# A change to a kernel

A Trainium2 kernel in Tile. Each change is traced through the code before it is run; then its result is given, and at the end why.

## The inputs

From the reference program:

~~~python
kernel_name = 'mk_conv_preact_d4_conv_nhwc128_e787d1'
~~~

The reference program's inputs, by name, type and shape:

~~~text
x: float32 [2, 128, 128, 128]
L0_conv_Wq: float32 [128, 128]
L0_conv_bq: float32 [128]
L0_conv_Wk: float32 [128, 128]
L0_conv_bk: float32 [128]
L0_conv_Wv: float32 [128, 128]
L0_conv_bv: float32 [128]
L0_conv_Wp: float32 [128, 128]
L0_conv_bp: float32 [128]
L0_conv_bias_table: float32 [2209, 4]
L1_conv_w1: float32 [128, 128, 16, 2]
L1_conv_w2: float32 [128, 128, 16, 2]
L1_conv_ff_w0: float32 [128, 512]
L1_conv_ff_b0: float32 [512]
L1_conv_ff_w1: float32 [512, 128]
L1_conv_ff_b1: float32 [128]
L1_conv_ln_g: float32 [128]
L1_conv_ln_b: float32 [128]
L2_conv_Wf: float32 [128, 128]
L2_conv_bf: float32 [128]
L2_conv_Wi: float32 [128, 128]
L2_conv_bi: float32 [128]
L2_conv_Wd: float32 [128, 128]
L2_conv_bd: float32 [128]
L2_conv_A_real: float32 [64, 7, 7]
L2_conv_A_imag: float32 [64, 7, 7]
L2_conv_B_real: float32 [64, 7, 7]
L2_conv_B_imag: float32 [64, 7, 7]
L3_conv_W_in: float32 [512, 128]
L3_conv_conv_w: float32 [256, 1, 3, 3]
L3_conv_conv_b: float32 [256]
L3_conv_x_proj_w: float32 [4, 40, 256]
L3_conv_dt_proj_w: float32 [4, 256, 8]
L3_conv_dt_proj_b: float32 [4, 256]
L3_conv_A_logs: float32 [1024, 16]
L3_conv_Ds: float32 [1024]
L3_conv_ln_w: float32 [256]
L3_conv_ln_b: float32 [256]
L3_conv_W_out: float32 [128, 256]
~~~

## The kernel

This version passes the check below. Parts that the changes do not touch are left out, as marked.

~~~python
import math
from contextlib import ExitStack, contextmanager
import numpy as np
import concourse.bass as bass
import concourse.tile as tile
from concourse import mybir
F32 = mybir.dt.float32
AF = mybir.ActivationFunctionType
ALU = mybir.AluOpType
PSUM = bass.MemoryType.PSUM
DRAM = bass.MemoryType.DRAM
P = 128
NB = 2
C = 128
HW = 128
NTOK = HW * HW
# ... lines 17 to 20 left out
class Consts:
    def __init__(self, ctx, tc, ins):
        nc = tc.nc
        pool = ctx.enter_context(tc.tile_pool(name="consts", bufs=1))
        self.ident = pool.tile([P, P], F32, name="ident")
        nc.sync.dma_start(self.ident, ins["c_ident"])
# ... lines 27 to 32 left out
def rsqrt_of(nc, out, in_, eps, mhalf):
    nc.gpsimd.tensor_scalar(out, in_, eps, None, ALU.add)
    nc.gpsimd.tensor_tensor(out, out, mhalf, ALU.pow)
def group_affine(tc, cs, small, psum, stats, scale, shift, tag, ps_tag="gn_ps"):
    nc = tc.nc
    mv = small.tile([P, 2], F32, name=f"gn_mv_{tag}", tag="gn_mv")
    nc.vector.bn_aggr(mv, stats)
    gm = psum.tile([P, 512], F32, name=f"gn_m_{tag}", tag=ps_tag)
    nc.tensor.matmul(gm[:, 0:1], cs.group, mv[:, 0:1], start=True, stop=True)
    mean = small.tile([P, 1], F32, name=f"gn_mean_{tag}", tag="gn_mean")
    nc.vector.tensor_copy(mean, gm[:, 0:1])
    dev = small.tile([P, 1], F32, name=f"gn_dev_{tag}", tag="gn_dev")
    nc.vector.tensor_tensor(dev, mv[:, 0:1], mean, ALU.subtract)
    var = small.tile([P, 1], F32, name=f"gn_var_{tag}", tag="gn_var")
    nc.vector.scalar_tensor_tensor(var, dev, dev, mv[:, 1:2], ALU.mult, ALU.add)
    gv = psum.tile([P, 512], F32, name=f"gn_v_{tag}", tag=ps_tag)
    nc.tensor.matmul(gv[:, 0:1], cs.group, var, start=True, stop=True)
    gvar = small.tile([P, 1], F32, name=f"gn_gv_{tag}", tag="gn_gv")
# ... lines 51 to 56 stand in the diff
    HP = HW + 2 * HS
    NW = HW // WS
    qscale = HD ** -0.5
# ... lines 60 to 70 stand in the diff
        wt = {}
        for k in ("q", "k", "v", "p"):
            wt[k] = w.tile([P, P], F32, name=f"w{k}T")
            nc.sync.dma_start(wt[k], ins[f"w{k}T"])
        bcol = {}
        for k in ("q", "k", "v"):
            bcol[k] = w.tile([P, 1], F32, name=f"b{k}col")
            nc.sync.dma_start(bcol[k], cols_of(ins[f"L0_conv_b{k}"], P))
        bias = w.tile([P, 2, NH, 1024], F32, name="relbias")
        tab = ins["table_rev"]
        for qt in range(2):
            for h in range(NH):
                for r in range(4):
                    ry = HS + 4 * qt + r
                    src = bass.AP(
                        tab.tensor,
                        tab.offset + h * tab.shape[1] + 736 - 31 - 47 * ry,
# ... lines 88 to 94 stand in the diff
        nc.vector.tensor_copy(bvx, bcol["v"].to_broadcast([P, P]))
        bprow = w.tile([P, P], F32, name="bprow")
        nc.sync.dma_start(bprow, rows_of(ins["L0_conv_bp"], P))
        rowps = ps_m.tile([P, 512], F32, name="rowps", tag="misc")
        nc.tensor.matmul(rowps[:, 0:P], bvx, wt["p"], start=True, stop=True)
        rowb = w.tile([P, P], F32, name="rowb")
# ... lines 101 to 110 stand in the diff
                )
# ... lines 112 to 259 stand in the diff
    with ExitStack() as ctx:
        pool = lambda name, bufs, **kw: ctx.enter_context(tc.tile_pool(name=name, bufs=bufs, **kw))
        w = pool("l1_w", 1)
        gtp = pool("l1_gt", 1)
        small = pool("l1_small", 2)
        d48 = w.tile([P, 48], F32, name="d48")
        nc.sync.dma_start(d48, ins["c_dft"])
        bd = w.tile([P, 512], F32, name="bd")
        nc.sync.dma_start(bd, ins["c_idft"])
        wsp = []
        for d in range(2):
            t = w.tile([P, 4096], F32, name=f"wsp{d}")
            nc.scalar.dma_start(t, ins[f"L1_conv_w{d + 1}"].rearrange("i o k r -> i (o k r)"))
            wsp.append(t.rearrange("i (o k r) -> i o k r", k=NM, r=2))
# ... lines 274 to 283 left out
        sc = w.tile([P, NB], F32, name="sc1")
        sh = w.tile([P, NB], F32, name="sh1")
        with tc.tile_pool(name="l1_gn_ps", bufs=1, space=PSUM) as gps:
            for b in range(NB):
                group_affine(tc, cs, small, gps, stats1[b], sc[:, b : b + 1], sh[:, b : b + 1], f"l1_{b}")
        sh0 = w.tile([P, NB], F32, name="sh1m0")
        nc.vector.tensor_scalar(sh0, sh, math.sqrt(HW), None, ALU.mult)
        for b in range(NB):
            gts = []
            with tc.tile_pool(name=f"l1_x_{b}", bufs=3) as xpool, \
                 tc.tile_pool(name=f"l1_f_{b}", bufs=2) as fpool, \
                 tc.tile_pool(name=f"l1_psa_{b}", bufs=2, space=PSUM) as psa:
                for d in range(2):
                    f = fpool.tile([P, 48, HW], F32, name=f"f_{b}_{d}", tag="f")
                    for blk in range(8):
                        n0 = blk * 16
                        xl = xpool.tile([P, 16, C], F32, name=f"xd_{b}_{d}_{blk}", tag="xd")
                        if d == 0:
                            nc.sync.dma_start(xl, x1[b, n0 : n0 + 16].rearrange("h w c -> w h c"))
                        else:
                            nc.sync.dma_start(xl, x1[b, :, n0 : n0 + 16, :])
                        for g in range(2):
                            fps = psa.tile([P, 8, 48], F32, name=f"fps_{b}_{d}_{blk}_{g}", tag="fps")
                            for j in range(8):
                                nc.tensor.matmul(
                                    fps[:, j, :], xl[:, 8 * g + j, :], d48, start=True, stop=True
                                )
                            n1 = n0 + 8 * g
                            nc.scalar.activation(
                                f[:, :, n1 : n1 + 8].rearrange("c k n -> c n k"), fps,
                                AF.Copy, scale=sc[:, b : b + 1],
                            )
                    nc.vector.tensor_scalar(f[:, 0, :], f[:, 0, :], sh0[:, b : b + 1], None, ALU.add)
                    gm = fpool.tile([P, HW, NCOMP], F32, name=f"gm_{b}_{d}", tag="gm")
                    for k in range(NM):
                        wr, wi = wsp[d][:, :, k, 0], wsp[d][:, :, k, 1]
                        fr, fi, nfi = f[:, k, :], f[:, NM + k, :], f[:, 2 * NM + k, :]
                        mps = psa.tile([P, 2, HW], F32, name=f"mps_{b}_{d}_{k}", tag="mps")
# ... lines 322 to 329 left out
                    for g in range(8):
                        tps = psa.tile([P, 4, P], F32, name=f"gtp_{b}_{d}_{g}", tag="gtps")
                        for j in range(4):
                            n0 = 4 * (4 * g + j)
                            nc.tensor.transpose(
                                tps[:, j, :], gm[:, n0 : n0 + 4, :].rearrange("o n k -> o (n k)"), cs.ident
                            )
                        if g % 2:
                            nc.vector.tensor_copy(gt[:, 4 * g : 4 * g + 4, :], tps)
                        else:
                            nc.scalar.copy(gt[:, 4 * g : 4 * g + 4, :], tps)
                    gts.append(gt)
            with tc.tile_pool(name=f"l1_acc_{b}", bufs=1) as accp, \
                 tc.tile_pool(name=f"l1_m_{b}", bufs=2) as mp, \
                 tc.tile_pool(name=f"l1_psb_{b}", bufs=2, space=PSUM) as psb, \
                 tc.tile_pool(name=f"l1_psc_{b}", bufs=1, space=PSUM) as psc:
                acc = accp.tile([P, HW, HW], F32, name=f"acc_{b}")
                for d in (1, 0):
                    for g in range(32):
                        ips = psb.tile([P, 4, HW], F32, name=f"ips_{b}_{d}_{g}", tag="ips")
# ... lines 350 to 352 left out
                        if d == 1:
                            nc.scalar.copy(
                                acc[:, :, 4 * g : 4 * g + 4].rearrange("o h w -> o w h"), ips
                            )
                        else:
                            part = acc[:, 4 * g : 4 * g + 4, :]
                            nc.vector.tensor_tensor(part, part, ips, ALU.add)
                for tb in range(32):
# ... lines 361 to 364 left out
                    src = acc[:, 4 * tb : 4 * tb + 4, :].rearrange("o h w -> o (h w)")
                    for j in range(4):
                        hps = psb.tile([P, 512], F32, name=f"hps_{t}_{j}", tag="hps")
                        nc.tensor.matmul(hps, fw0[:, j * P : (j + 1) * P], src, start=True, stop=True)
                        nc.scalar.activation(h1[:, j, :], hps, AF.Relu, bias=fb0[:, j : j + 1])
                    ops = psb.tile([P, 4, C], F32, name=f"ops1_{t}", tag="ops1")
                    for r in range(4):
                        for j in range(4):
                            nc.tensor.matmul(
                                ops[:, r, :], h1[:, j, r * P : (r + 1) * P], fw1[:, j, :],
# ... lines 375 to 378 left out
                    nc.vector.tensor_tensor(h2, ops, wide(rows["ff_b1"]), ALU.add)
                    st = mp.tile([P, 4, 6], F32, name=f"st1_{t}", tag="st1")
                    mv = mp.tile([P, 4, 2], F32, name=f"mv1_{t}", tag="mv1")
                    for r in range(4):
                        nc.vector.bn_stats(st[:, r, :], h2[:, r, :])
# ... lines 384 to 393 left out
                    xo = mp.tile([P, 4, C], F32, name=f"xo1_{t}", tag="xo1")
                    nc.vector.tensor_tensor(xo, h2, xr, ALU.add)
                    nc.sync.dma_start(x2[b, 4 * tb : 4 * tb + 4].rearrange("r w c -> w r c"), xo)
                    xps = psc.tile([P, 4, P], F32, name=f"xps1_{t}", tag="xps1")
# ... lines 398 to 400 left out
def layer2(tc, cs, ins, x2, x3, stats2, stats3):
    nc = tc.nc
    R = 4
    HC = C // 2
    with ExitStack() as ctx:
        pool = lambda name, bufs, **kw: ctx.enter_context(tc.tile_pool(name=name, bufs=bufs, **kw))
        w = pool("l2_w", 1)
        two = pool("l2_two", 2)
        ps_g = pool("l2_ps_g", 2, space=PSUM)
        ps_t = pool("l2_ps_t", 2, space=PSUM)
# ... lines 411 to 436 left out
        for b in range(NB):
            sc = two.tile([P, 1], F32, name=f"sc2_{b}", tag="sc2")
            sh = two.tile([P, 1], F32, name=f"sh2_{b}", tag="sh2")
# ... lines 440 to 451 left out
        for it in range(HW // R):
# ... lines 453 to 456 left out
            xl = full("xl")
# ... lines 458 to 467 left out
                aps = ps_t.tile([P, 2, 2 * C], F32, name=f"aps_{it}_{g}", tag="tps")
# ... lines 469 to 476 left out
            rec = two.tile([P, R, HC], F32, name=f"rec2_{it}", tag="rec2")
# ... lines 478 to 483 left out
            for g in range(2):
                tps = ps_t.tile([P, 4, P], F32, name=f"tps2_{it}_{g}", tag="tps")
# ... lines 486 to 514 left out
            nc.vector.scalar_tensor_tensor(de, de, 0.0, v, ALU.max, ALU.add)
# ... lines 516 to 523 left out
            nc.vector.tensor_tensor(v[:, :, hi], t1[:, :, hi], t2[:, :, hi], ALU.add)
# ... lines 525 to 530 left out
            for step in range(4):
# ... lines 532 to 534 left out
                nc.vector.tensor_tensor(t1, t1, t2, ALU.add)
                if step < 3:
# ... lines 537 to 539 left out
                    nc.gpsimd.tensor_tensor(tr, dm[:, :, lo], dm[:, :, hi], ALU.add)
                    both = lambda a: a.unsqueeze(2).to_broadcast([P, G, 2, HC])
                    half = lambda a: a.rearrange("p g (r c) -> p g r c", r=2)
                    nc.scalar.activation(dm, dm, AF.Square)
                    nc.vector.tensor_tensor(half(dm), half(dm), both(bc), ALU.add)
                    nc.vector.tensor_tensor(half(om), half(om), both(tr), ALU.mult)
                nc.vector.tensor_tensor(v, v, t1, ALU.add)
            xo = full("xo")
            nc.vector.tensor_tensor(xo, xl, v, ALU.add)
            for b in range(NB):
                nc.sync.dma_start(
                    x3[b, u0 : u0 + R].rearrange("r w c -> w r c"), xo[:, b * R : (b + 1) * R, :]
                )
                xps = ps_x.tile([P, 4, P], F32, name=f"xps2_{it}_{b}", tag="xps2")
                for r in range(R):
                    nc.tensor.transpose(xps[:, r, :], xo[:, b * R + r, :], cs.ident)
                nc.vector.bn_stats(stats3[b][:, it, :], xps.rearrange("p a b -> p (a b)"))
def layer3_conv(tc, cs, ins, x3, xs, xst, sc, sh):
    nc = tc.nc
    with ExitStack() as ctx:
        pool = lambda name, bufs, **kw: ctx.enter_context(tc.tile_pool(name=name, bufs=bufs, **kw))
        w = pool("l3a_w", 1)
        one = pool("l3a_one", 1)
        two = pool("l3a_two", 2)
        ps_t = pool("l3a_ps_t", 2, space=PSUM)
        ps_c = pool("l3a_ps_c", 4, space=PSUM)
# ... lines 566 to 572 left out
        for b in range(NB):
            for hg in range(4):
# ... lines 575 to 582 left out
                end = min(32 * hg + 33, HW)
                while r < end:
                    n = min(4, end - r)
                    xl = two.tile([P, 4, C], F32, name=f"x3l_{b}_{hg}_{r}", tag="x3l")
                    nc.sync.dma_start(xl[:, 0:n, :], x3[b, r : r + n].rearrange("r w c -> w r c"))
                    tps = ps_t.tile([P, 4, P], F32, name=f"x3t_{b}_{hg}_{r}", tag="x3t")
                    for j in range(n):
                        nc.tensor.transpose(tps[:, j, :], xl[:, j, :], cs.ident)
                    p0 = r - 32 * hg + 1
                    nc.vector.tensor_scalar(
                        xpad[:, p0 : p0 + n, 1:129], tps[:, 0:n, :],
                        sc[:, b : b + 1], sh[:, b : b + 1], ALU.mult, ALU.add,
                    )
                    r += n
                xw = two.tile([P, 2, 4, 32, 32], F32, name=f"xw_{b}_{hg}", tag="xw")
                for g in range(8):
                    for e in range(2):
                        cps = ps_c.tile([P, 4, HW], F32, name=f"cps_{b}_{hg}_{g}_{e}", tag="cps")
                        for tap in range(9):
                            dy, dx = tap // 3, tap % 3
                            nc.tensor.matmul(
                                cps, cw[:, tap, e * P : (e + 1) * P],
                                xpad[:, 4 * g + dy : 4 * g + dy + 4, dx : dx + HW],
                                start=(tap == 0), stop=(tap == 8),
                            )
                        for r in range(4):
                            nc.scalar.activation(
                                xw[:, e, :, 4 * g + r, :],
                                cps[:, r, :].rearrange("p (g w) -> p g w", w=32),
                                AF.Silu, bias=cb[:, e : e + 1],
                            )
                xv = one.tile([P, 2, 4, 32, 32], F32, name=f"xv_{b}_{hg}", tag="xv")
                for wg in range(4):
                    t = f"{b}_{hg}_{wg}"
                    for e in range(2):
                        nc.gpsimd.tensor_copy(
                            xv[:, e, wg], xw[:, e, wg].rearrange("p h w -> p w h")
                        )
                        nc.sync.dma_start(
                            xs[0, b, hg, wg, :, e, :], xw[:, e, wg].rearrange("p h w -> p (h w)")
# ... lines 623 to 625 left out
                        )
                    xt = two.tile([P, 8, 256], F32, name=f"xt_{t}", tag="xt")
                    for g in range(4):
                        tps = ps_t.tile([P, 2, 2, P], F32, name=f"xtps_{t}_{g}", tag="x3t")
                        for j in range(2):
                            for e in range(2):
                                h0 = 4 * (2 * g + j)
                                nc.tensor.transpose(
                                    tps[:, j, e, :],
                                    xw[:, e, wg, h0 : h0 + 4, :].rearrange("p h w -> p (h w)"),
                                    cs.ident,
                                )
                        nc.vector.tensor_copy(
# ... lines 639 to 663 stand in the diff
    with ExitStack() as ctx:
        pool = lambda name, bufs, **kw: ctx.enter_context(tc.tile_pool(name=name, bufs=bufs, **kw))
        w = pool("l3b_w", 1)
        one = pool("l3b_one", 1)
        two = pool("l3b_two", 2)
        three = pool("l3b_three", 3)
        four = pool("l3b_four", 4)
        ps_u = pool("l3b_ps_u", 3, space=PSUM)
        ps_y = pool("l3b_ps_y", 1, space=PSUM)
        ps_m = pool("l3b_ps_m", 3, space=PSUM)
        dr = pool("l3b_dr", 3, space=DRAM)
        tc.keep_in_program_order(
            nc.scalar.preload_act_table_set("natural_log_exp_and_others")
# ... lines 677 to 685 left out
        for i in range(2):
# ... lines 687 to 689 left out
            xds.append(t)
        dsk = w.tile([P, 2, 2, 2], F32, name="dsk")
        nc.sync.dma_start(dsk.rearrange("p a b c -> p (a b c)"), cols_of(ins["L3_conv_Ds"], 1024))
        nc.vector.tensor_tensor(dsk[:, 0], dsk[:, 0], dsk[:, 1], ALU.add)
        na = w.tile([P, 4, 32], F32, name="na")
        nc.sync.dma_start(na, ins["A_logs_t"])
        nc.scalar.activation(na, na, AF.Exp)
        nc.vector.tensor_scalar(na, na, -1.0, None, ALU.mult)
        parts = [
            (b, order + 2 * back, s, sub)
            for b in range(NB)
# ... lines 701 to 706 left out
        held = {}
# ... lines 708 to 712 left out
        def load_x(i):
# ... lines 714 to 717 left out
            held[i] = {"xc": xc}
        def load_u(i):
            b, k, s, sub = parts[i]
            _, (hg, wg) = place(i)
            ut = one.tile([P, 4, 256], F32, name=f"ut_{tag_of(i)}", tag="ut")
            px = xst[b, hg, wg]
            if k % 2:
                cols = px.rearrange("(h t w) d -> w h t d", h=32, w=4)
                for w4 in range(4):
                    nc.sync.dma_start(
                        ut[32 * w4 : 32 * w4 + 32], cols[w4, :, 4 * sub : 4 * sub + 4, :]
# ... lines 729 to 733 left out
            held[i]["ut"] = ut
        def project(i):
            k = parts[i][1]
            v = held[i]
            xps = ps_m.tile([P, T], F32, name=f"xdps_{tag_of(i)}", tag="misc")
            for e in range(2):
                nc.tensor.matmul(
                    xps[0:NX, :], xpw[:, k, e, :], v["xc"][:, e, :], start=(e == 0), stop=(e == 1)
                )
            v["xps"] = xps
        def projected(i):
            v = held[i]
            xd = xds[i % 2]
            nc.scalar.copy(xd[0:NX, :], v["xps"][0:NX, :])
# ... lines 748 to 750 left out
        def ranks(i):
            k = parts[i][1]
            v = held[i]
            bps = ps_m.tile([P, 4, NX], F32, name=f"btps_{tag_of(i)}", tag="misc")
            for j in range(4):
                nc.tensor.transpose(
                    bps[:, j, :], v["xd"][0:NX, j * P : (j + 1) * P], cs.ident[0:NX, 0:NX]
                )
            dps = []
            for e in range(2):
                ps = ps_m.tile([P, T], F32, name=f"dtps_{tag_of(i)}_{e}", tag="misc")
                nc.tensor.matmul(
                    ps, dtw[:, k, e * P : (e + 1) * P], v["xd"], start=True, stop=True
                )
                dps.append(ps)
            v["bps"], v["dps"] = bps, dps
        def softplus_a(i):
            v = held[i]
# ... lines 769 to 771 left out
            ae = one.tile([P, 2, T], F32, name=f"ae_{t}", tag="ae")
            dl = one.tile([P, 2, T], F32, name=f"dl_{t}", tag="dl")
# ... lines 774 to 777 left out
            nc.scalar.activation(ae, ae, AF.Exp, scale=-1.0)
            v["bt"], v["ae"], v["dl"] = bt, ae, dl
        def softplus_b(i):
            v = held[i]
            up = one.tile([P, 2, T], F32, name=f"up_{tag_of(i)}", tag="up")
            nc.vector.tensor_scalar(up, v["ae"], 1.0, None, ALU.add)
            v["up"] = up
        def softplus_c(i):
            v = held[i]
# ... lines 787 to 793 left out
        def spread(i):
            v = held[i]
            t = tag_of(i)
            nc.vector.tensor_tensor(v["dl"], v["dl"], v["ae"], ALU.subtract)
            dd = dr.tile([2, P, T], F32, name=f"dd_{t}", tag="dd")
            nc.sync.dma_start(dd.rearrange("e p t -> p e t"), v["dl"])
            db = two.tile([P, 8, T], F32, name=f"db_{t}", tag="db")
            for n in range(4):
                src = bass.AP(dd.tensor, dd.offset, [[T, 32], [32 * T, 8], [1, T]])
                nc.sync.dma_start(db[32 * n : 32 * n + 32], src)
            cb = two.tile([P, 4, T], F32, name=f"cb_{t}", tag="cb")
            cd = v["cd"]
            for n in range(4):
                src = bass.AP(cd.tensor, cd.offset + n * T, [[0, 32], [4 * T, 4], [1, T]])
                nc.sync.dma_start(cb[32 * n : 32 * n + 32], src)
            v["db"], v["cb"] = db, cb
        def turn(i):
            v = held[i]
            v["tps"] = []
            for g in range(2):
                tps = ps_m.tile([P, 2, 2, P], F32, name=f"dltps_{tag_of(i)}_{g}", tag="misc")
                for j in range(2):
                    for e in range(2):
                        p0 = (2 * g + j) * P
                        nc.tensor.transpose(tps[:, j, e, :], v["dl"][:, e, p0 : p0 + P], cs.ident)
                v["tps"].append(tps)
        def turned(i):
            v = held[i]
            du = two.tile([P, 4, 256], F32, name=f"du_{tag_of(i)}", tag="du")
            for g in range(2):
                nc.vector.tensor_tensor(
                    du[:, 2 * g : 2 * g + 2, :], v["ut"][:, 2 * g : 2 * g + 2, :],
                    v["tps"][g].rearrange("p j e d -> p j (e d)"), ALU.mult,
                )
            v["du"] = du
# ... lines 829 to 843 left out
        def unturn(i):
            v = held[i]
            v["ytps"] = []
            for g in range(2):
                tps = ps_m.tile([P, 2, 2, P], F32, name=f"ytps_{tag_of(i)}_{g}", tag="misc")
# ... lines 849 to 853 left out
        def store(i):
# ... lines 855 to 862 left out
            if k % 2 == 0:
                dst = ys[b, k].rearrange("(i j) d -> j i d", j=P)[:, i0 : i0 + 4, :]
            else:
                dst = ys[b, k].rearrange("(j i) d -> j i d", i=P)[:, i0 : i0 + 4, :]
# ... lines 867 to 872 left out
        def exponentials(g):
            i, s = divmod(g, 8)
            q, e = divmod(s, 2)
            k = parts[i][1]
            da = three.tile([P, 4, T], F32, name=f"da_{tag_of(i)}_{s}", tag="da")
            for j in range(4):
                c = 8 * q + 4 * e + j
                nc.scalar.activation(
                    da[:, j, :], held[i]["db"][:, 4 * e + j, :], AF.Exp, scale=na[:, k, c : c + 1]
                )
            held[i][("da", s)] = da
        def products(g):
            i, s = divmod(g, 8)
            q, half = divmod(s, 2)
# ... lines 887 to 904 left out
        def sums(g):
# ... lines 906 to 908 left out
            if q == 0:
                v.setdefault("yps", {})[e] = ps_y.tile(
# ... lines 911 to 918 left out
        def tiles(g):
# ... lines 920 to 930 left out
            c0 = 8 * q + 4 * e
# ... lines 932 to 946 left out
            last = hs[:, :, 0:1] if rev else hs[:, :, T - 1 : T]
# ... lines 948 to 952 left out
        slots = 8 * len(parts)
# ... lines 954 to 967 left out
def layer3_out(tc, cs, ins, x3, ys, out, sc, sh):
    nc = tc.nc
    D = 256
    with ExitStack() as ctx:
        pool = lambda name, bufs, **kw: ctx.enter_context(tc.tile_pool(name=name, bufs=bufs, **kw))
        w = pool("l3c_w", 1)
        two = pool("l3c_two", 2)
        ps = pool("l3c_ps", 2, space=PSUM)
# ... lines 976 to 984 left out
        for b in range(NB):
            for it in range(32):
                t = f"{b}_{it}"
                r0 = 4 * it
                xl = two.tile([P, 4, C], F32, name=f"xl3_{t}", tag="xl3")
# ... lines 990 to 995 left out
                tps = ps.tile([P, 4, P], F32, name=f"xt3_{t}", tag="xt3")
# ... lines 997 to 1036 left out
                ops = ps.tile([P, 4, C], F32, name=f"ops3_{t}", tag="ops3")
# ... lines 1038 to 1042 left out
                xo = two.tile([P, 4, C], F32, name=f"xo3_{t}", tag="xo3")
                nc.vector.tensor_tensor(xo, ops, xl, ALU.add)
                nc.sync.dma_start(out[b, r0 : r0 + 4].rearrange("r w c -> w r c"), xo)
def program(tc, ins, out):
    nc = tc.nc
    with ExitStack() as ctx:
        dram = ctx.enter_context(tc.tile_pool(name="scratch", bufs=1, space=DRAM))
        cs = Consts(ctx, tc, ins)
        keep = ctx.enter_context(tc.tile_pool(name="keep", bufs=1))
# ... lines 1052 to 1057 left out
        stats = {}
        for j, n in ((1, 64), (2, 32), (3, 32)):
            stats[j] = [keep.tile([P, n, 6], F32, name=f"stats{j}_{b}") for b in range(NB)]
# ... lines 1061 to 1063 left out
        sc = keep.tile([P, NB], F32, name="sc3")
        sh = keep.tile([P, NB], F32, name="sh3")
        with tc.tile_pool(name="l3_gn", bufs=2) as small, \
# ... lines 1067 to 1079 left out
    two = np.where(k == 0, 1.0, 2.0)
# ... lines 1081 to 1142 left out
~~~

## The check

Each version is built for the chip and then run in the instruction-level simulator with its race detector on. The run must end, and the outputs must be finite and agree with the reference within bounds. A version can fail by a data race, a semaphore race, a deadlock, NaN or inf, wrong values, a read of memory that it has not written, or a refusal by the build. The simulator fills memory that was never written with NaN and refuses most reads of bytes that still belong to an earlier tile. Tile gives a tile its slot at its first write; tiles of one tag take their slots in the order in which the code first writes them, while other ready work may be reordered; a deadlock over slots is found when the kernel is built.

## Change 1, to the kernel above

~~~diff
--- before.py
+++ after.py
@@ -51,6 +51,25 @@
     nc.vector.tensor_copy(gvar, gv[:, 0:1])
     rsqrt_of(nc, scale, gvar, 1e-5, cs.mhalf[:, 0:1])
     nc.vector.tensor_scalar(shift, mean, scale, -1.0, ALU.mult, ALU.mult)
+@contextmanager
+def in_order(tc):
+    cur = tc.nc.cur_bb
+    first = len(cur.bb.instructions)
+    mark = cur.bb.instructions[first - 1]
+    yield
+    assert tc.nc.cur_bb is cur
+    traced = list(cur.bb.instructions)
+    start = next(k for k in reversed(range(len(traced))) if traced[k] is mark) + 1
+    last = {}
+    for i in traced[start:]:
+        prev = last.get(i.engine)
+        if prev is not None:
+            tc.add_manual_dep(
+                i, prev.name,
+                mybir.DependencyInfo(mybir.DependencyClass.NoSync, mybir.DependencyReason.DATA),
+                reason="in_order",
+            )
+        last[i.engine] = i
 def layer0(tc, cs, ins, x, x1, stats1):
     nc = tc.nc
     NH, HD, WS, HS = 4, 32, 16, 8
@@ -60,11 +79,10 @@
     with ExitStack() as ctx:
         pool = lambda name, bufs, **kw: ctx.enter_context(tc.tile_pool(name=name, bufs=bufs, **kw))
         w = pool("l0_w", 1)
-        big = pool("l0_big", 1)
+        one = pool("l0_one", 1)
         two = pool("l0_two", 2)
         three = pool("l0_three", 3)
-        pair = pool("l0_pair", 2)
-        ps_s = pool("l0_ps_s", 2, space=PSUM)
+        ps_s = pool("l0_ps_s", 1, space=PSUM)
         ps_t = pool("l0_ps_t", 2, space=PSUM)
         ps_o = pool("l0_ps_o", 1, space=PSUM)
         ps_m = pool("l0_ps_m", 1, space=PSUM)
@@ -88,7 +106,7 @@
                         [[1, 32], [47, 32], [1, 32]],
                     )
                     p0 = 96 - 32 * r
-                    nc.sync.dma_start(
+                    nc.scalar.dma_start(
                         bias[p0 : p0 + 32, qt, h, :].rearrange("p (a b) -> p a b", b=32), src
                     )
         bvx = w.tile([P, P], F32, name="bvx")
@@ -101,10 +119,78 @@
         nc.vector.tensor_tensor(rowb, rowps[:, 0:P], bprow, ALU.add)
         def turned(a):
             return a.rearrange("p (a q) -> p a q", q=P)[:, :, ::-1]
-        def window(b, wh, ww, xp, kc):
-            t = f"{b}_{wh}_{ww}"
+        stats, affine = {}, {}
+        xs_, kc = {}, {}
+        def stats_load(b, blk):
+            if blk == 0:
+                stats[b] = one.tile([P, 32, 6], F32, name=f"st0_{b}", tag=f"st0_{b}")
+            xl = two.tile([P, 8, C], F32, name=f"xl_{b}_{blk}", tag="xl")
+            nc.sync.dma_start(xl, x[b, blk * 8 : blk * 8 + 8].rearrange("r w c -> w r c"))
+            stats[b, blk] = xl
+        def stats_group(b, blk, g, ps, tag):
+            xl = stats[b, blk]
+            tps = ps.tile([P, 4, P], F32, name=f"xt_{b}_{blk}_{g}", tag=tag)
+            for j in range(4):
+                nc.tensor.transpose(tps[:, j, :], xl[:, 4 * g + j, :], cs.ident)
+            nc.vector.bn_stats(stats[b][:, blk * 2 + g, :], tps.rearrange("p a b -> p (a b)"))
+        def normalise(b):
+            sc = one.tile([P, 1], F32, name=f"sc0_{b}", tag=f"sc0_{b}")
+            sh = one.tile([P, 1], F32, name=f"sh0_{b}", tag=f"sh0_{b}")
+            group_affine(tc, cs, two, ps_m, stats[b], sc, sh, f"l0_{b}", "misc")
+            affine[b] = (sc, sh)
+        def strip_load(b, k, half):
+            r0 = 16 * k - 8 + 8 * half
+            flip = r0 < 0 or r0 >= HW
+            if flip:
+                r0 = 1 if r0 < 0 else HW - 9
+            xl = two.tile([P, 8, C], F32, name=f"xs_{b}_{k}_{half}", tag="xl")
+            nc.sync.dma_start(xl, x[b, r0 : r0 + 8].rearrange("r w c -> w r c"))
+            if half == 0:
+                xs_[b, k] = three.tile([P, WS, HP], F32, name=f"xp_{b}_{k}", tag="xp")
+            xs_[b, k, half] = (xl, flip)
+        def strip_group(b, k, half, g, ps, tag):
+            xl, flip = xs_[b, k, half]
+            sc, sh = affine[b]
+            tps = ps.tile([P, 4, P], F32, name=f"xq_{b}_{k}_{half}_{g}", tag=tag)
+            for j in range(4):
+                r = 4 * g + j
+                nc.tensor.transpose(tps[:, j, :], xl[:, 7 - r if flip else r, :], cs.ident)
+            r = 8 * half + 4 * g
+            nc.scalar.activation(
+                xs_[b, k][:, r : r + 4, HS : HS + HW], tps, AF.Identity, bias=sh, scale=sc
+            )
+        def strip_sides(b, k):
+            xp = xs_[b, k]
+            nc.gpsimd.tensor_copy(xp[:, :, 0:HS], xp[:, :, 2 * HS : HS : -1])
+            nc.gpsimd.tensor_copy(xp[:, :, HS + HW : HP], xp[:, :, HP - 10 : HP - 18 : -1])
+        def keys(b, k, j):
+            if j == 0:
+                kc[b, k] = three.tile([P, WS, HP], F32, name=f"kc_{b}_{k}", tag="kc")
+            cols = slice(384 * j, 384 * j + 384)
+            kps = ps_m.tile([P, 512], F32, name=f"kps_{b}_{k}_{j}", tag="misc")
+            nc.tensor.matmul(
+                kps[:, 0:384], wt["k"], xs_[b, k].rearrange("p a b -> p (a b)")[:, cols],
+                start=True, stop=True,
+            )
+            nc.vector.tensor_scalar(
+                kc[b, k].rearrange("p a b -> p (a b)")[:, cols], kps[:, 0:384],
+                bcol["k"], None, ALU.add,
+            )
+        def strip_now(b, k):
+            for half in range(2):
+                strip_load(b, k, half)
+                for g in range(2):
+                    strip_group(b, k, half, g, ps_t, "tps")
+            strip_sides(b, k)
+            for j in range(6):
+                keys(b, k, j)
+        wins = [(b, wh, ww) for b in range(NB) for wh in range(NW) for ww in range(NW)]
+        held = {}
+        def residual(m):
+            b, wh, ww = wins[m]
             r0, c0 = wh * WS, ww * WS
-            xres = two.tile([P, 2, C], F32, name=f"xres_{t}", tag="xres")
+            v = held.setdefault(m, {})
+            xres = two.tile([P, 2, C], F32, name=f"xres_{m}", tag="xres")
             for qt in range(2):
                 nc.sync.dma_start(
                     xres[:, qt, :], x[b, r0 + 8 * qt : r0 + 8 * qt + 8, c0 : c0 + WS, :]
@@ -112,148 +198,275 @@
             nc.gpsimd.tensor_tensor(
                 xres, xres, rowb.unsqueeze(1).to_broadcast([P, 2, C]), ALU.add
             )
-            xw = pair.tile([P, 1024], F32, name=f"xw_{t}", tag="x4k")
-            nc.gpsimd.tensor_copy(
-                xw.rearrange("p (a b) -> p a b", b=32), xp[:, r0 : r0 + 32, c0 : c0 + 32]
-            )
-            qps = ps_m.tile([P, 512], F32, name=f"qps_{t}", tag="misc")
-            nc.tensor.matmul(
-                qps[:, 0:256], wt["q"],
-                xp[:, r0 + HS : r0 + HS + WS, c0 + HS : c0 + HS + WS], start=True, stop=True,
-            )
-            qT = two.tile([P, 256], F32, name=f"qT_{t}", tag="qT")
+            v["xres"] = xres
+        def pixels(m):
+            b, wh, ww = wins[m]
+            c0 = ww * WS
+            v = held.setdefault(m, {})
+            xw = one.tile([P, 2, 512], F32, name=f"xw_{m}", tag="xw")
+            for g in range(2):
+                nc.gpsimd.tensor_copy(
+                    xw[:, g].rearrange("p (a b) -> p a b", b=32), xs_[b, wh + g][:, :, c0 : c0 + 32]
+                )
+            v["xw"] = xw
+        def queries(m):
+            b, wh, ww = wins[m]
+            c0 = ww * WS
+            v = held.setdefault(m, {})
+            qps = ps_m.tile([P, 512], F32, name=f"qps_{m}", tag="misc")
+            for g in range(2):
+                nc.tensor.matmul(
+                    qps[:, P * g : P * g + P], wt["q"],
+                    xs_[b, wh + g][:, 8 - 8 * g : 16 - 8 * g, c0 + HS : c0 + HS + WS],
+                    start=True, stop=True,
+                )
+            qT = two.tile([P, 256], F32, name=f"qT_{m}", tag="qT")
             nc.vector.tensor_scalar(
                 turned(qT), qps[:, 0:256].rearrange("p (a q) -> p a q", q=P),
                 bcol["q"], qscale, ALU.add, ALU.mult,
             )
-            v = two.tile([P, 8, P], F32, name=f"v_{t}", tag="v")
-            for g in range(2):
-                vps = ps_m.tile([P, 512], F32, name=f"vps_{t}_{g}", tag="misc")
-                for j in range(4):
-                    k0 = (4 * g + j) * P
-                    nc.tensor.matmul(
-                        vps[:, j * P : (j + 1) * P], xw[:, k0 : k0 + P], wt["v"], start=True, stop=True
-                    )
-                nc.scalar.copy(v[:, 4 * g : 4 * g + 4, :], vps)
-            sums = two.tile([P, 2, NH], F32, name=f"sums_{t}", tag="sums")
-            out_ps = ps_o.tile([P, 256], F32, name=f"ops_{t}", tag="ops")
+            v["qT"] = qT
+        def values(m, g):
+            v = held[m]
+            if g == 0:
+                v["v"] = two.tile([P, 8, P], F32, name=f"v_{m}", tag="v")
+            vps = ps_m.tile([P, 512], F32, name=f"vps_{m}_{g}", tag="misc")
+            for j in range(4):
+                nc.tensor.matmul(
+                    vps[:, j * P : (j + 1) * P], v["xw"][:, g, j * P : (j + 1) * P], wt["v"],
+                    start=True, stop=True,
+                )
+            nc.scalar.copy(v["v"][:, 4 * g : 4 * g + 4, :], vps)
+        def scores(u, g):
+            m, qt = divmod(u, 2)
+            b, wh, ww = wins[m]
+            c0 = ww * WS
+            v = held[m]
+            v["sps", qt, g] = []
             for h in range(NH):
                 hp = slice(HD * h, HD * h + HD)
-                pT = two.tile([P, 8, 256], F32, name=f"pT_{t}_{h}", tag="pT")
-                for qt in range(2):
-                    sps = ps_s.tile([P, 1024], F32, name=f"sps_{t}_{h}_{qt}", tag="sps")
-                    for g in range(2):
-                        nc.tensor.matmul(
-                            sps[:, 512 * g : 512 * g + 512],
-                            qT[hp, qt * P : (qt + 1) * P],
-                            kc[wh + g][hp, :, c0 : c0 + 32],
-                            start=True, stop=True,
-                        )
-                    s = pair.tile([P, 1024], F32, name=f"s_{t}_{h}_{qt}", tag="s")
-                    nmax = three.tile([P, 1], F32, name=f"nm_{t}_{h}_{qt}", tag="nmax")
-                    nc.vector.tensor_tensor_reduce(
-                        s, sps, bias[:, qt, h, :], op0=ALU.add, op1=ALU.min,
-                        scale=-1.0, scalar=3.0e38, accum_out=nmax,
+                sps = ps_s.tile([P, 512], F32, name=f"sps_{u}_{g}_{h}", tag=f"sps{h}")
+                nc.tensor.matmul(
+                    sps, v["qT"][hp, qt * P : (qt + 1) * P], kc[b, wh + g][hp, :, c0 : c0 + 32],
+                    start=True, stop=True,
+                )
+                v["sps", qt, g].append(sps)
+        def biased(u, g, h):
+            m, qt = divmod(u, 2)
+            v = held[m]
+            if g == 0 and h == 0:
+                v["s", qt] = two.tile([P, NH, 1024], F32, name=f"s_{u}", tag="s")
+                v["nm", qt] = two.tile([P, 3, NH], F32, name=f"nm_{u}", tag="nm")
+                if qt == 0:
+                    v["sums"] = two.tile([P, 2, NH], F32, name=f"sums_{m}", tag="sums")
+            cols = slice(512 * g, 512 * g + 512)
+            nc.vector.tensor_tensor_reduce(
+                v["s", qt][:, h, cols], v["sps", qt, g][h], bias[:, qt, h, cols],
+                op0=ALU.add, op1=ALU.min, scale=-1.0, scalar=3.0e38,
+                accum_out=v["nm", qt][:, g, h : h + 1],
+            )
+        def exponentials(u):
+            m, qt = divmod(u, 2)
+            v = held[m]
+            s, nm = v["s", qt], v["nm", qt]
+            nc.vector.tensor_tensor(nm[:, 2, :], nm[:, 0, :], nm[:, 1, :], ALU.min)
+            for h in range(NH):
+                nc.scalar.activation(
+                    s[:, h, :], s[:, h, :], AF.Exp, bias=nm[:, 2, h : h + 1], scale=-1.0,
+                    accum_out=v["sums"][:, qt, h : h + 1],
+                )
+        def turn(u, c):
+            m, qt = divmod(u, 2)
+            h, g = divmod(c, 2)
+            v = held[m]
+            if c == 0:
+                v["pT", qt] = two.tile([P, NH, 8, P], F32, name=f"pT_{u}", tag="pT")
+            tps = ps_t.tile([P, 4, P], F32, name=f"tps_{u}_{c}", tag="tps")
+            for j in range(4):
+                k0 = (4 * g + j) * P
+                nc.tensor.transpose(tps[:, j, :], v["s", qt][:, h, k0 : k0 + P], cs.ident)
+            dst = v["pT", qt][:, h, 4 * g : 4 * g + 4, :]
+            if g == 0:
+                nc.vector.tensor_copy(dst, tps)
+            else:
+                nc.scalar.copy(dst, tps)
+        def outputs(u):
+            m, qt = divmod(u, 2)
+            v = held[m]
+            if qt == 0:
+                v["ops"] = ps_o.tile([P, 256], F32, name=f"ops_{m}", tag="ops")
+            pT = v["pT", qt]
+            for j in range(8):
+                for h in range(NH):
+                    hp = slice(HD * h, HD * h + HD)
+                    nc.tensor.matmul(
+                        v["ops"][hp, qt * P : (qt + 1) * P], v["v"][:, j, hp], pT[:, h, j, :],
+                        start=(j == 0), stop=(j == 7),
                     )
-                    nc.scalar.activation(
-                        s, s, AF.Exp, bias=nmax, scale=-1.0, accum_out=sums[:, qt, h : h + 1]
-                    )
-                    for g in range(2):
-                        tps = ps_t.tile([P, 4, P], F32, name=f"tps_{t}_{h}_{qt}_{g}", tag="tps")
-                        for j in range(4):
-                            k0 = (4 * g + j) * P
-                            nc.tensor.transpose(tps[:, j, :], s[:, k0 : k0 + P], cs.ident)
-                        dst = pT[:, 4 * g : 4 * g + 4, qt * P : (qt + 1) * P]
-                        if g == 0:
-                            nc.vector.tensor_copy(dst, tps)
-                        else:
-                            nc.scalar.copy(dst, tps)
-                for j in range(8):
-                    nc.tensor.matmul(
-                        out_ps[hp, :], v[:, j, hp], pT[:, j, :], start=(j == 0), stop=(j == 7)
-                    )
-            rec = two.tile([P, 2, NH], F32, name=f"rec_{t}", tag="rec")
-            nc.vector.reciprocal(rec, sums)
-            recx = two.tile([P, 2, P], F32, name=f"recx_{t}", tag="recx")
+        def reciprocals(m):
+            v = held[m]
+            rec = two.tile([P, 2, NH], F32, name=f"rec_{m}", tag="rec")
+            nc.vector.reciprocal(rec, v["sums"])
+            recx = two.tile([P, 2, P], F32, name=f"recx_{m}", tag="recx")
             for qt in range(2):
                 nc.gpsimd.tensor_copy(
                     recx[:, qt, :].rearrange("p (h d) -> p h d", d=HD),
                     rec[:, qt, :].unsqueeze(2).to_broadcast([P, NH, HD]),
                 )
-            rps = ps_m.tile([P, 512], F32, name=f"rps_{t}", tag="misc")
+            v["recx"] = recx
+        def spread(m):
+            v = held[m]
+            rps = ps_m.tile([P, 512], F32, name=f"rps_{m}", tag="misc")
             for qt in range(2):
                 nc.tensor.matmul(
-                    rps[:, qt * P : (qt + 1) * P], recx[:, qt, :], cs.ident, start=True, stop=True
-                )
-            rT = two.tile([P, 256], F32, name=f"rT_{t}", tag="rT")
+                    rps[:, qt * P : (qt + 1) * P], v["recx"][:, qt, :], cs.ident,
+                    start=True, stop=True,
+                )
+            rT = two.tile([P, 256], F32, name=f"rT_{m}", tag="rT")
             nc.scalar.copy(rT, rps[:, 0:256])
-            aT = two.tile([P, 256], F32, name=f"aT_{t}", tag="aT")
+            v["rT"] = rT
+        def weighted(m):
+            v = held[m]
+            aT = two.tile([P, 256], F32, name=f"aT_{m}", tag="aT")
             nc.vector.tensor_tensor(
-                turned(aT), out_ps.rearrange("p (a q) -> p a q", q=P),
-                rT.rearrange("p (a q) -> p a q", q=P), ALU.mult,
+                turned(aT), v["ops"].rearrange("p (a q) -> p a q", q=P),
+                v["rT"].rearrange("p (a q) -> p a q", q=P), ALU.mult,
             )
-            pps = ps_m.tile([P, 512], F32, name=f"pps_{t}", tag="misc")
+            v["aT"] = aT
+        def project(m):
+            b, wh, ww = wins[m]
+            r0, c0 = wh * WS, ww * WS
+            v = held[m]
+            pps = ps_m.tile([P, 512], F32, name=f"pps_{m}", tag="misc")
             for qt in range(2):
                 nc.tensor.matmul(
-                    pps[:, qt * P : (qt + 1) * P], aT[:, qt * P : (qt + 1) * P], wt["p"],
+                    pps[:, qt * P : (qt + 1) * P], v["aT"][:, qt * P : (qt + 1) * P], wt["p"],
                     start=True, stop=True,
                 )
-            xo = two.tile([P, 2, C], F32, name=f"xo_{t}", tag="xo")
+            xo = two.tile([P, 2, C], F32, name=f"xo_{m}", tag="xo")
             nc.vector.tensor_tensor(
-                xo, pps[:, 0:256].rearrange("p (a c) -> p a c", c=C), xres, ALU.add
+                xo, pps[:, 0:256].rearrange("p (a c) -> p a c", c=C), v["xres"], ALU.add
             )
             for qt in range(2):
                 nc.sync.dma_start(
                     x1[b, r0 + 8 * qt : r0 + 8 * qt + 8, c0 : c0 + WS, :], xo[:, qt, :]
                 )
-            xps = ps_m.tile([P, 512], F32, name=f"xps_{t}", tag="misc")
+            v["xo"] = xo
+        def measure(m):
+            b, wh, ww = wins[m]
+            v = held.pop(m)
+            xps = ps_m.tile([P, 512], F32, name=f"xps_{m}", tag="misc")
             for qt in range(2):
-                nc.tensor.transpose(xps[:, qt * P : (qt + 1) * P], xo[:, qt, :], cs.ident)
+                nc.tensor.transpose(xps[:, qt * P : (qt + 1) * P], v["xo"][:, qt, :], cs.ident)
             nc.vector.bn_stats(stats1[b][:, wh * NW + ww, :], xps[:, 0:256])
-        for b in range(NB):
-            xp = big.tile([P, HP, HP], F32, name=f"xp_{b}", tag="xp")
-            stats = two.tile([P, 32, 6], F32, name=f"st0_{b}", tag="st0")
+        def background(u):
+            m, qt = divmod(u, 2)
+            b, wh, ww = wins[m]
+            t = 2 * ww + qt
+            k = wh + 2
+            if k <= NW:
+                if t in (0, 2):
+                    strip_load(b, k, t // 2)
+                if 1 <= t <= 4:
+                    strip_group(b, k, (t - 1) // 2, (t - 1) % 2, ps_m, "misc")
+                if t == 5:
+                    strip_sides(b, k)
+                if 6 <= t <= 11:
+                    keys(b, k, t - 6)
+            if b + 1 < NB:
+                if k <= NW:
+                    if t == 11:
+                        stats_load(b + 1, 2 * wh)
+                    if t == 12:
+                        stats_load(b + 1, 2 * wh + 1)
+                    if 12 <= t:
+                        j = t - 12
+                        stats_group(b + 1, 2 * wh + j // 2, j % 2, ps_m, "misc")
+                else:
+                    if t == 0:
+                        stats_load(b + 1, 14)
+                    if t == 1:
+                        stats_load(b + 1, 15)
+                    if 1 <= t <= 4:
+                        stats_group(b + 1, 14 + (t - 1) // 2, (t - 1) % 2, ps_m, "misc")
+                    if t == 6:
+                        normalise(b + 1)
+                    if t in (6, 8):
+                        strip_load(b + 1, 0, (t - 6) // 2)
+                    if 7 <= t <= 10:
+                        strip_group(b + 1, 0, (t - 7) // 2, (t - 7) % 2, ps_m, "misc")
+                    if t == 11:
+                        strip_sides(b + 1, 0)
+                    if 12 <= t <= 14:
+                        keys(b + 1, 0, t - 12)
+        slots = 2 * len(wins)
+        with in_order(tc):
             for blk in range(16):
-                xl = pair.tile([P, 8, C], F32, name=f"xl_{b}_{blk}", tag="x4k")
-                nc.sync.dma_start(xl, x[b, blk * 8 : blk * 8 + 8].rearrange("r w c -> w r c"))
+                stats_load(0, blk)
                 for g in range(2):
-                    tps = ps_t.tile([P, 4, P], F32, name=f"xt_{b}_{blk}_{g}", tag="tps")
-                    for j in range(4):
-                        nc.tensor.transpose(tps[:, j, :], xl[:, 4 * g + j, :], cs.ident)
-                    r = blk * 8 + g * 4
-                    nc.scalar.copy(xp[:, HS + r : HS + r + 4, HS : HS + HW], tps)
-                    nc.vector.bn_stats(
-                        stats[:, blk * 2 + g, :], tps.rearrange("p a b -> p (a b)")
-                    )
-            sc = two.tile([P, 1], F32, name=f"sc0_{b}", tag="sc0")
-            sh = two.tile([P, 1], F32, name=f"sh0_{b}", tag="sh0")
-            group_affine(tc, cs, two, ps_m, stats, sc, sh, f"l0_{b}", "misc")
-            for q in range(8):
-                part = xp[:, HS + 16 * q : HS + 16 * q + 16, HS : HS + HW]
-                if q % 2:
-                    nc.vector.tensor_scalar(part, part, sc, sh, ALU.mult, ALU.add)
-                else:
-                    nc.scalar.activation(part, part, AF.Identity, bias=sh, scale=sc)
-            mid = slice(HS, HS + HW)
-            nc.gpsimd.tensor_copy(xp[:, mid, 0:HS], xp[:, mid, 2 * HS : HS : -1])
-            nc.gpsimd.tensor_copy(xp[:, mid, HS + HW : HP], xp[:, mid, HP - 10 : HP - 18 : -1])
-            nc.gpsimd.tensor_copy(xp[:, 0:HS, :], xp[:, 2 * HS : HS : -1, :])
-            nc.gpsimd.tensor_copy(xp[:, HS + HW : HP, :], xp[:, HP - 10 : HP - 18 : -1, :])
-            kc = {}
-            def keys(k):
-                kc[k] = three.tile([P, WS, HP], F32, name=f"kc_{b}_{k}", tag="kc")
-                flat = kc[k].rearrange("p a b -> p (a b)")
-                src = xp[:, k * WS : (k + 1) * WS, :].rearrange("p a b -> p (a b)")
-                for j in range(6):
-                    cols = slice(384 * j, 384 * j + 384)
-                    kps = ps_m.tile([P, 512], F32, name=f"kps_{b}_{k}_{j}", tag="misc")
-                    nc.tensor.matmul(kps[:, 0:384], wt["k"], src[:, cols], start=True, stop=True)
-                    nc.vector.tensor_scalar(flat[:, cols], kps[:, 0:384], bcol["k"], None, ALU.add)
-            keys(0)
-            for wh in range(NW):
-                keys(wh + 1)
-                for ww in range(NW):
-                    window(b, wh, ww, xp, kc)
+                    stats_group(0, blk, g, ps_t, "tps")
+            normalise(0)
+            strip_now(0, 0)
+            strip_now(0, 1)
+            residual(0)
+            pixels(0)
+            queries(0)
+            values(0, 0)
+            values(0, 1)
+            for u in range(-1, slots + 3):
+                m, qt = divmod(u, 2)
+                live = 0 <= u < slots
+                ahead = 0 <= u + 1 < slots
+                if qt == 1 and ahead and (m + 1) % (NW * NW) == 0 and m >= 0:
+                    b = wins[m + 1][0]
+                    for j in (3, 4, 5):
+                        keys(b, 0, j)
+                    strip_now(b, 1)
+                    pixels(m + 1)
+                    queries(m + 1)
+                    values(m + 1, 0)
+                    values(m + 1, 1)
+                edge = lambda n: n < len(wins) and n % (NW * NW) != 0
+                if ahead:
+                    scores(u + 1, 0)
+                if qt == 0 and m >= 1:
+                    if m - 1 < len(wins):
+                        weighted(m - 1)
+                for i in range(4):
+                    if ahead:
+                        biased(u + 1, 0, i)
+                    if live:
+                        turn(u, i)
+                if qt == 0 and 1 <= m <= len(wins):
+                    project(m - 1)
+                if qt == 1 and 0 <= m and edge(m + 1):
+                    values(m + 1, 0)
+                if ahead:
+                    scores(u + 1, 1)
+                for i in range(4):
+                    if ahead:
+                        biased(u + 1, 1, i)
+                    if live:
+                        turn(u, 4 + i)
+                if ahead:
+                    exponentials(u + 1)
+                if qt == 0 and 0 <= m < len(wins):
+                    if m + 1 < len(wins):
+                        residual(m + 1)
+                    if edge(m + 1):
+                        pixels(m + 1)
+                        queries(m + 1)
+                if qt == 1 and 0 <= m < len(wins):
+                    reciprocals(m)
+                    spread(m)
+                if live:
+                    outputs(u)
+                if qt == 0 and 1 <= m <= len(wins):
+                    measure(m - 1)
+                if qt == 1 and 0 <= m and edge(m + 1):
+                    values(m + 1, 1)
+                if live:
+                    background(u)
 def layer1(tc, cs, ins, x1, x2, stats1, stats2):
     nc = tc.nc
     NM, NCOMP, HID = 16, 32, 512
@@ -639,25 +852,6 @@
                             xt[:, 2 * g : 2 * g + 2, :], tps.rearrange("p j e d -> p j (e d)")
                         )
                     nc.sync.dma_start(xst[b, hg, wg].rearrange("(t p) d -> p t d", p=P), xt)
-@contextmanager
-def in_order(tc):
-    cur = tc.nc.cur_bb
-    first = len(cur.bb.instructions)
-    mark = cur.bb.instructions[first - 1]
-    yield
-    assert tc.nc.cur_bb is cur
-    traced = list(cur.bb.instructions)
-    start = next(k for k in reversed(range(len(traced))) if traced[k] is mark) + 1
-    last = {}
-    for i in traced[start:]:
-        prev = last.get(i.engine)
-        if prev is not None:
-            tc.add_manual_dep(
-                i, prev.name,
-                mybir.DependencyInfo(mybir.DependencyClass.NoSync, mybir.DependencyReason.DATA),
-                reason="in_order",
-            )
-        last[i.engine] = i
 def layer3_scan(tc, cs, ins, xs, xst, ys):
     nc = tc.nc
     NS, DR, NX, T = 16, 8, 40, 512
~~~

### Trace

1. Hunks, in order.
 - `in_order` moves above `layer0`. It adds a NoSync edge between consecutive instructions of each engine.
 - Pools: `big` and `pair` go, `one` comes, and `ps_s` drops to bufs=1 with tags `sps0..3`.
 - The bias loads move to `nc.scalar`.
 - The whole-image `xp` becomes strips of [P,16,144] (tag `xp`, 3 slots). `kc` keeps 3 slots. `xl` has 2.
 - `window` is split into `residual` through `measure`. `s` and `pT` grow to 16 KiB each (2 slots), and `xw` has 1 slot.
 - A loop `u = -1..258` and `background(u)` run everything inside `in_order`.
 - The old definition of `in_order` is removed below.

2. `in_order` and the bias loads. The helper's text is unchanged, is defined before both users, and `contextmanager` is imported. `mark` needs an earlier instruction; the weight loads supply many. The bias DMAs write one tile that `biased` reads, and Tile supplies that wait whichever queue issues them. Plain copies are legal on the ACT queue.

3. PSUM banks. `sps0..3` take 4 at 512 fp32 each, `ps_t` 2, `ps_o` 1 and `ps_m` 1, which makes 8 of 8.

4. SBUF bytes per partition.
 - w: 32768+2048+1536+~100 = 36452.
 - one: 1536+128+4096 = 5760.
 - two: xl 8192, v 8192, s 32768, pT 32768, six 1 KiB tags doubled 12288, small ~650, giving 94858.
 - three: 6×9216 = 55296.
 - The sum is about 192366. The printed stats in `keep` add 6144, and the consts about 1 to 2 KiB.
 - That is near 200000, against about 212992 usable. The old layer held 82944 for `xp` alone and came to slightly more.

5. Strip contents. `r0 = 16k-8+8*half`. For k=0, half=0, r0=-8, flipped to 1, and slot r takes `xl[:, 7-r]`, which is image row 8-r. The old copy from padded rows 16..9 gave rows 8..1, so they match. For k=4, r0 is 56 and 64, with no flip. For k=8, half=1, r0=128, so rows 119..126 are reversed to 126..119; the old slice 134..127 minus 8 gives the same. The side copies use the old column slices with source and destination disjoint. Each strip has 16 rows written and then both sides, so nothing is left NaN.

6. Window operands. Queries take strip wh rows 8..15 for g=0 and strip wh+1 rows 0..7 for g=1, which are padded rows r0+8..r0+23 as before. Keys per g are 16×32 = 512 columns, and `xw[:, g]` has the same order, so block 4g+j agrees in `s`, `pT` and `v`. The minimum over both halves goes to `nm[:,2]` before the Exp, giving the old maximum. `recx` and `turned` are unchanged in meaning.

7. Does a strip get overwritten while read? In row wh the strips wh and wh+1 are live. Strip wh+2 is first written at t=1, when wh-1 must be free. The last `pixels`/`queries` of row wh-1 ran at t=12 of that row, and the t=14 call already belongs to row wh. `kc[wh+2]` starts at t=6; `kc[wh-1]` was last read by `scores` issued at t=14 of the previous row. Strip wh+2 is complete at t=5 and its keys at t=11, ahead of `pixels` at t=14 and `scores` at t=15. Closed.

8. Image change. With b=0, wh=7, k=9: stats blocks 0..13 were done in rows 0..6 (t=12..15), and 14 and 15 run at t=1..4, so all 32 entries exist before `normalise(1)` at t=6. Strip 0 groups run at t=7..10, sides at 11, keys 0..2 at 12..14. Its `xp` slot is that of strip (0,6), which is finished. At u=127, keys 3..5 run and then `strip_now(1,1)`. The `xp` tiles outstanding are (0,7), (0,8) and (1,0); (0,7) was last read by `queries(63)` at u=124. For `kc`, (0,7) was last read by `scores(127)`, issued at u=126. Both free before the new first write. `pixels(64)` then needs `xw`, last read by `values(63,1)` at u=125. `edge(64)` is false, so nothing is issued twice.

9. Can in-order engines deadlock on a slot? That needs an old tile's reader or writer traced at or after the new tile's first write.
 - `misc` (1 slot): every helper writes and drains it at once, including both tiles of `group_affine`.
 - `sps{h}` (1 slot): `scores(u+1,0)`, four `biased`, then `scores(u+1,1)`.
 - `ops` (1 slot): `weighted(m-1)` precedes `outputs(2m)` in the same iteration.
 - `s`: s_{u+1} is written while s_u is read; s_{u-1} ended with its `turn` 7. `pT` is the same via `outputs(u-1)`.
 - `v`: v_{m+1} starts at u=2m+1, while v_{m-1} ended at 2m-1.
 - `xw`: `pixels(m+1)` at u=2m follows `values(m,1)` at 2m-1.
 - `xres`: `project(m-1)` precedes `residual(m+1)` at u=2m.
 - `sums`: sums_m starts at 2m-1, and sums_{m-2} was read at 2m-3.
 - `xl`: two loads outstanding at most; at t=2 half 1 takes the other slot while half 0 still has a group to come.
 No reader or writer comes late, so each wait points backward in trace order.

10. Interleaved accumulation in `outputs`. The j loop is outer and h inner, so four groups are open in one bank, at partitions 32h. The Trainium skill's PSUM page says a starting matmul clears written-bits per bank and 32-partition quadrant, and that groups in different quadrants of one bank are independent. Each h owns one quadrant. The qt=1 start clears bits only; the finished qt=0 data stay. All eight regions are written before `weighted`. These matmuls use all 128 rows, so they differ only in column tile.

11. `scores` uses four row tiles (K=32). The tensor engine tiling rule forbids different row tiles in one bank at the same time, per the Trainium skill's PSUM page; here head h always goes to its own `sps{h}` bank. `qT[hp]` and `kc[hp]` start on the same partition. The vector reduce has one PSUM tensor input and one SBUF one, which is legal.

12. Loop ends. u=-1 gives m=-1, qt=1: only scores, biased and exponentials of unit 0, whose `held[0]` comes from `residual(0)`. u=255 has `ahead` false. u=256 runs `weighted`, `project` and `measure` of 127. u=258 has m=129 and runs nothing. `held.pop(m-1)` at u=2m follows its last use.

13. Does a NoSync edge weaken a real dependency between neighbours, such as the last `accum_out` into `nm` and the minimum that reads it? The edge is added beside Tile's own tracked read-after-write, and the printed helper removes nothing. How the builder merges two edges on one pair is not printed, so no finding rests on it.

14. No fault was found. The riskiest access is `strip_now(1,1)` at u=127 writing third slots of `xp` and `kc`; it is closed by `queries(63)` at u=124 and `scores(u + 1, 0)` at u=126. The forecast is that the version passes, with the remaining doubt on unseen builder behaviour.

Verdict before the run: it passes the check (chance of passing: 86 in 100).

### Result

The version passed the check. It also gave the right result on a Trainium2 chip.

## Why change 1 passed

A near version read memory that it had not written, or went out of bounds:

~~~text
RuntimeError: Attempt to read data for sbuf tensor kc_1_0_18301 (id: 1119) accessed memory that's potentially conflicting with
  - kc_0_6_10622 (line 168, 
~~~

From that version to this one:

~~~diff
--- before.py
+++ after.py
@@ -375,7 +375,5 @@
                     keys(b, k, t - 6)
             if b + 1 < NB:
-                s = 16 * wh + t
                 if k <= NW:
-                    i = 3 * wh + t - 12
                     if t == 11:
                         stats_load(b + 1, 2 * wh)
@@ -400,5 +398,5 @@
                     if t == 11:
                         strip_sides(b + 1, 0)
-                    if t >= 12:
+                    if 12 <= t <= 14:
                         keys(b + 1, 0, t - 12)
         slots = 2 * len(wins)
@@ -422,5 +420,5 @@
                 if qt == 1 and ahead and (m + 1) % (NW * NW) == 0 and m >= 0:
                     b = wins[m + 1][0]
-                    for j in (4, 5):
+                    for j in (3, 4, 5):
                         keys(b, 0, j)
                     strip_now(b, 1)
~~~

The easiest place to break is the change of image, where the keys of strip 0 of image 1 are made in two pieces. `if 12 <= t <= 14:` issues `keys(b + 1, 0, t - 12)` for pieces 0 to 2. At u=127 `for j in (3, 4, 5):` issues the rest, ahead of `scores(u + 1, 0)` in that same iteration. Pieces of 384 cover 6×384 = 2304 = 16×144 columns, so all of `kc[1, 0]` is written before window 64 reads its 16 rows.

The near version had `if t >= 12:` and `for j in (4, 5):`. Its piece 3 came from `background(127)`, which stands last in iteration u=127, after both `scores(128, g)` calls. Piece 3 is columns 1152 to 1535: rows 8 and 9 and the first 96 columns of row 10. `scores(128, 0)` reads columns 0 to 31 of every row, so it met those bytes unwritten.

`kc` has three slots, and (1,0) is the tenth tile, so it takes the slot of (0,6). The message names exactly `kc_1_0` and `kc_0_6`. It does not name the reader; likely it is the matmul of `scores(128, 0)`. The rule, a refused read of bytes that still belong to an earlier tile, comes from the check's description and the message. The removed `s` and `i` are unused.

The trace in hindsight. Step 8 decided it: it counts "keys 0..2 at 12..14" and puts 3 to 5 at u=127, which covers all six pieces. It does not say that they precede `scores(128, 0)`, the order on which the near version broke. Step 14 ranks the `xp` and `kc` slot reuse as riskiest instead; that reuse does close. The recount gives about 192300 bytes in step 4, eight banks in step 3, and the same last readers in steps 7 to 9. The pass settles step 4's space doubt, which rested partly on unprinted consts tiles. It also settles for this program step 13's doubt about the builder's merging of edges, left open there. The chip result was right too.

To carry over. When the pieces of one tile are divided between a background schedule and a catch-up block, check that every piece is issued once and stands in code order before the first read of the whole tile, above all at the hand-over between images.
